# A change to a kernel

A Trainium2 kernel in raw Bass. Each change is traced through the code before it is run; then its result is given, and at the end why.

## The inputs

The reference program's inputs, by name, type and shape:

~~~text
x: float32 [12500, 96]
src: int32 [200000]
dst: int32 [200000]
edge_attr_32: float32 [200000, 32]
L1_gnn_W1_msg: float32 [96, 96]
L1_gnn_W1_edge: float32 [32, 96]
L1_gnn_W1_root: float32 [96, 96]
L1_gnn_b1: float32 [96]
L1_gnn_W2_msg: float32 [96, 96]
L1_gnn_W2_edge: float32 [32, 96]
L1_gnn_W2_root: float32 [96, 96]
L1_gnn_b2: float32 [96]
~~~

## The kernel

This version passes the check below. Parts that the changes do not touch are left out, as marked.

~~~python
from contextlib import ExitStack
import numpy as np
import concourse.bass as bass
from concourse import mybir
F32 = mybir.dt.float32
BF16 = mybir.dt.bfloat16
I32 = mybir.dt.int32
U32 = mybir.dt.uint32
ALU = mybir.AluOpType
ACT = mybir.ActivationFunctionType
AXIS = mybir.AxisListType
P = 128
N, D = 12500, 96
E, DE = 200000, 32
GRP = 4
GROUPS = -(-E // (P * GRP))
COLS = GROUPS * GRP
SLOTS = P * COLS
RING = 8
UNIT = 4
HOTS = 4
SCANS = 4
SWEEPS = -(-GROUPS // RING)
LAST = GROUPS - (SWEEPS - 1) * RING
W = GRP * P
TILES = -(-N // P)
LEFT = N - (TILES - 1) * P
CHUNK = 7
CHUNKS = TILES // CHUNK
NPAD = P * TILES
X = D + 2
WIDE = NPAD + P
BIG = float(np.finfo(np.float32).max)
EPS = 1e-5
SLOPE = 0.01
ROUNDS = 4
ARENA = 10112
BANK = 512
PREP_START = 3
PREP_ALL = 13
PREP_MAX = 17
assert CHUNK * CHUNKS == TILES and CHUNKS % 2 == 0 and RING == 2 * UNIT and UNIT < LAST < RING
assert 6 * COLS <= TILES * D and N < NPAD
def known(q):
    return isinstance(q, int)
def after(q, n):
    return q >= n if known(q) else True
def pipeline(engine, body, lag):
    first = 2 + lag + (2 + lag) % 2
    pairs = (CHUNKS - first - 1) // 2
# ... lines 51 to 57 left out
def has(k, lag):
    return 0 <= k - lag < CHUNKS if known(k) else True
def gnn(nc, x, srcs, cur, prev, nxt, cur_r, prev_r, eat, wm1, we1, wr1, b1, wm2, we2, wr2, b2, out):
    with ExitStack() as ctx:
        def sb(name, shape, dt=F32):
            return ctx.enter_context(nc.sbuf_tensor(name, shape, dt))
        def sem(name):
            return ctx.enter_context(nc.semaphore(name))
        def sems(name, of, slots=0):
            one = (lambda n: [sem(f"{n}_slot{s}") for s in range(slots)]) if slots else sem
            return {k: one(f"{name}_{k}") for k in of}
        flags = nc.dram_tensor("flags", (SLOTS,), F32).ap()
        tables = [nc.dram_tensor(f"table{r}", (NPAD, D), F32).ap() for r in range(ROUNDS)]
        comp = sb("comp", [X, WIDE])
# ... lines 72 to 74 left out
        cur_i, prev_i, next_i = (part[k].bitcast(I32) for k in range(3))
        hi_i, relf = prev_i, part[1]
        node1, startf, endf = part[3:6]
        row_cur, row_prev, row_flag = part[0].bitcast(I32), part[1].bitcast(I32), part[2]
        src_sb = sb("src_sb", [P, COLS], U32)
        meta = sb("meta", [P, 3, COLS], BF16)
        start_b = sb("start_b", [P, COLS], BF16)
        base = sb("base", [1, COLS], I32)
        node_base = sb("node_base", [1, TILES], I32)
        base_f = sb("base_f", [1, TILES])
        counts = sb("counts", [1, TILES])
        rows = sb("rows", [P, RING, GRP, X])
        arena = sb("arena", [P, ARENA])
        def carve(at, shape, dt=F32, parts=P):
            n = int(np.prod(shape[1:]))
            w = n if dt == F32 else n // 2
            v = arena[0:parts, at:at + w]
            v = v if dt == F32 else v.bitcast(dt)
            names = "abcd"[:len(shape) - 1]
            if len(names) > 1:
                v = v.rearrange(f"p ({' '.join(names)}) -> p {' '.join(names)}",
                                **{c: m for c, m in zip(names, shape[1:])})
            return v, at + w
        hot, at = carve(0, [P, HOTS, GRP, P])
        tile_hot, at2 = carve(at, [P, HOTS, GRP, TILES], BF16)
        fe, at = carve(at, [P, 2, UNIT * W])
        run, at = carve(at, [D, SCANS, W], parts=D)
        runT, at = carve(at, [P, SCANS, GRP, D])
        assert max(at, at2) <= ARENA
        win_c, at = carve(0, [P, 2, CHUNK, X])
        spread_c, at = carve(at, [P, 2, CHUNK, P])
        hbuf, at = carve(at, [P, 2, CHUNK, D])
        nout, at = carve(at, [P, 2, CHUNK, D])
        hT, at = carve(at, [D + 1, 2, CHUNK * P], parts=D + 1)
        tmp, at = carve(at, [P, CHUNK, D])
        win_f, at = carve(at, [X, 2, CHUNK, P], parts=X)
# ... lines 111 to 114 left out
        tile_at = sb("tile_at", [P, TILES])
        stats = sb("stats", [P, 2, CHUNK, 6])
        mv = sb("mv", [P, 2, CHUNK, 2])
        std = sb("std", [P, 2, CHUNK])
        rstd = sb("rstd", [P, 2, CHUNK])
        nbias = sb("nbias", [P, 2, CHUNK])
        eps = sb("eps", [P, 1])
        ident = sb("ident", [P, P])
        ident_b = sb("ident_b", [P, P], BF16)
        upto_b = sb("upto_b", [P, P], BF16)
        ones_b = sb("ones_b", [P, 1], BF16)
        iota_0 = sb("iota_0", [P, P])
        iota_1 = sb("iota_1", [P, P])
        iota_b = sb("iota_b", [P, P], BF16)
        wcat = sb("wcat", [D + 1, 2, 2 * D])
        we = sb("we", [P, 2, D])
        ps = ctx.enter_context(nc.psum_tensor("ps", [P, 8 * BANK], F32))
        WIN, ROWS, RUNT, COUNT = 0, 2 * BANK, 6 * BANK, 2 * BANK
        TRANS, PROD = 2 * BANK, 4 * BANK
        SPREAD = {0: (4 * BANK, 6 * BANK), 1: (0, 0), 2: (0, 0), 3: (4 * BANK, 6 * BANK)}
        LAG_SPREAD = {0: 1, 1: 0, 2: 0, 3: 1}
        LAG_PROD = {1: 2, 2: 2}
        LAGS = {0: 1, 1: 3, 2: 3, 3: 1}
        POOL_HOTS = {0: 2, 1: 7, 2: 5, 3: 4}
        rounds, sums, maxima, projected = range(ROUNDS), (0, 1), (2, 3), (1, 2)
# ... lines 140 to 142 left out
        const, xpad = sem("constants_made"), sem("x_padding_made")
        pool_go, dve_go = sem("pool_goes_on"), sem("dve_goes_on")
        prep, dveinit, cleared = sem("prep_steps"), sem("dve_init"), sem("comp_cleared")
        ranked = sem("ranks_in_psum")
        landed = {r: [sem(f"rows_landed_{r}_slot{k}") for k in range(RING)] for r in rounds}
        fe_in = sems("flags_and_edge_features_in", maxima, 2)
        ids_ready = sem("node_ids_in_rows")
        hot_ready, picked = sems("onehots_ready", rounds), sems("window_ready", rounds)
        folded = sems("window_in_comp", rounds)
        tile_ready, counted = sem("tile_onehots_ready"), sem("segments_counted")
        count_steps = sem("count_steps")
        rows_ps, scanned = sems("rows_in_psum", maxima), sems("scanned", maxima)
        runT_ps, runT_sb = sems("running_transposed", maxima), sems("running_in_sbuf", maxima)
        wins = sems("windows_copied", rounds)
        win_ps, win_sb = sems("windows_transposed", rounds), sems("windows_in_sbuf", rounds)
        spread_1h, spread_ps = sems("spread_onehots_of_pool", rounds), sems("nodes_in_psum", rounds)
        spread_1h_dve = sems("spread_onehots_of_dve", [r for r in rounds if POOL_HOTS[r] < CHUNK])
        rel_ready, stepA = sems("node_rel_ready", rounds), sems("node_steps", rounds)
# ... lines 161 to 163 left out
        prod, root_sb = sems("products_ready", projected), sems("root_ready", projected)
# ... lines 165 to 167 left out
        STEPS = {0: 4, 1: 2, 2: 2, 3: 3}
        READ = {0: 3, 1: 1, 2: 1, 3: 1}
        def table_view(t, q):
            return t[bass.ds(q * (CHUNK * P), CHUNK * P), :].rearrange("(t p) d -> p t d", p=P)
        def chunk(buffer, q):
            return buffer[:, bass.ds(q * (CHUNK * D), CHUNK * D)].rearrange("p (t d) -> p t d", t=CHUNK)
        def sweeps(engine, body):
            body(0, RING)
            with engine.Fori(1, SWEEPS - 1) as i:
                body(i, RING)
            body(SWEEPS - 1, LAST)
        def numbers(engine, ap):
            return nc.values_load_multi_w_load_instructions(
                ap, engines=[engine], min_val=0, max_val=NPAD,
                skip_runtime_bounds_check_because="ranks are below the count of nodes")[1]
        block = ctx.enter_context(nc.Block())
        @block.sync
        def _(sp):
            sp.wait_ge(xpad, 1)
            def load_x(g):
                t0, t1 = 2 * CHUNK * g, min(2 * CHUNK * (g + 1), TILES - 1)
                sp.dma_start(xs[:, t0 * D:t1 * D].rearrange("p (t d) -> p t d", d=D),
                             x[t0 * P:t1 * P, :].rearrange("(t p) d -> p t d", p=P)).then_inc(s_x[g], 16)
                if t1 == TILES - 1:
                    sp.dma_start(xs[0:LEFT, t1 * D:], x[t1 * P:N, :]).then_inc(s_x[g], 16)
# ... lines 193 to 206 left out
            def store_table(r):
                with sp.Fori(0, CHUNKS // 2) as i:
                    for s in range(2):
                        if r == 0:
                            sp.wait_ge(stepA[0], (i * 2 + s) * STEPS[0] + READ[0])
                        else:
                            sp.wait_ge(out_sb[r], i * 2 + (s + 1))
                        sp.dma_start(table_view(tables[r + 1], i * 2 + s), nout[:, s]).then_inc(tstored[r + 1][s], 16)
            def load_units(r):
                def unit(i, u, n):
                    if after(i, 1):
                        sp.wait_ge(scanned[r], i * RING + (u * UNIT - UNIT))
                    at = bass.ds(i * (RING * W) + u * UNIT * W, n * W)
                    sp.dma_start(fe[0:D, u, 0:n * W],
                                 flags[at].rearrange("(a n) -> a n", a=1).to_broadcast([D, n * W])).then_inc(fe_in[r][u], 16)
                    sp.dma_start(fe[D:P, u, 0:n * W], eat[:, at]).then_inc(fe_in[r][u], 16)
# ... lines 223 to 242 left out
            with sp.Fori(0, CHUNKS - 1) as q:
                sp.wait_ge(stepA[3], q * STEPS[3] + STEPS[3])
                sp.dma_start(table_view(out, q), chunk(xs, q)).then_inc(out_stored, 16)
            sp.wait_ge(stepA[3], CHUNKS * STEPS[3])
            t0 = TILES - CHUNK
            sp.dma_start(out[t0 * P:(TILES - 1) * P, :].rearrange("(t p) d -> p t d", p=P),
                         xs[:, t0 * D:(TILES - 1) * D].rearrange("p (t d) -> p t d", d=D)).then_inc(out_stored, 16)
            sp.dma_start(out[(TILES - 1) * P:N, :], xs[0:LEFT, (TILES - 1) * D:]).then_inc(out_stored, 16)
            sp.wait_ge(out_stored, 16 * (CHUNKS + 1))
        @block.gpsimd
        def _(pool):
            pool.memset(ident[:], 0.0).then_inc(const, 1)
            pool.memset(ident_b[:], 0.0).then_inc(const, 1)
            pool.memset(upto_b[:], 1.0).then_inc(const, 1)
            pool.memset(ones_b[:], 1.0).then_inc(const, 1)
            pool.wait_ge(const, 4)
            for eye in (ident, ident_b):
                pool.affine_select(out=eye[:], in_=eye[:], compare_op=ALU.not_equal, fill=1.0, base=0,
                                   pattern=[[-1, P]], channel_multiplier=1).then_inc(const, 1)
            pool.affine_select(out=upto_b[:], in_=upto_b[:], compare_op=ALU.is_ge, fill=0.0, base=0,
                               pattern=[[1, P]], channel_multiplier=-1).then_inc(const, 1)
            pool.wait_ge(const, 7)
            pool.affine_select(out=upto_b[:], in_=upto_b[:], compare_op=ALU.is_gt, fill=0.0, base=0,
                               pattern=[[0, P]], channel_multiplier=1).then_inc(const, 1)
            for to, w, step, first in ((iota_0, P, 1, 0), (iota_1, P, 1, 1), (iota_b, P, 1, 0), (tile_at, TILES, P, 0)):
                pool.iota(to[:], pattern=[[step, w]], base=first, channel_multiplier=0,
                          allow_small_or_imprecise_dtypes=True).then_inc(const, 1)
            pool.memset(comp[:], 0.0).then_inc(cleared, 1)
            pool.wait_ge(s_src, 16)
            for r in range(ROUNDS):
                for s in range(2):
                    pool.wait_ge(tstored[r][s], 16 * (CHUNKS // 2))
                used = picked[r] if r in sums else rows_ps[r]
                for g in range(GROUPS):
                    if g >= RING:
                        pool.wait_ge(used, g - RING + 1)
                    for j in range(GRP):
                        c = g * GRP + j
                        pool.indirect_dma_start(rows[:, g % RING, j, 0:D], None, tables[r][:, :],
                                                bass.IndirectOffsetOnAxis(src_sb[:, c:c + 1], 0)
                                                ).then_inc(landed[r][g % RING], 16)
                pool.wait_ge(folded[r], COLS)
                def spread(k, s):
                    if not has(k, 0):
                        return
                    pool.wait_ge(rel_ready[r], k + 1)
                    if after(k, 2):
                        pool.wait_ge(spread_ps[r], k - 1)
                    pool.sem_inc(pool_go, 1)
                    for j in range(POOL_HOTS[r]):
                        pool.tensor_scalar(spread_c[:, s, j, :], iota_1[:, :], rel_c[:, s, j:j + 1],
                                           None, ALU.is_equal).then_inc(spread_1h[r], 1)
                pipeline(pool, spread, 0)
        @block.scalar
        def _(act):
# ... lines 298 to 303 left out
            def deviation(k, q, s):
                act.wait_ge(aggr_done[k], q * CHUNK + CHUNK)
                if after(q, 2):
                    act.wait_ge(rstd_done[k], q - 1)
                act.activation(std[:, s], mv[:, s, :, 1], ACT.Sqrt, bias=eps[:, 0:1]).then_inc(std_done[k], 1)
            def norm(k, q, s):
                act.wait_ge(nbias_done[k], q + 1)
                if after(q, 2):
                    if k == 0:
                        act.wait_ge(tstored[0][s], (q // 2) * 16)
                    else:
                        act.wait_ge(ht_ps[1], q - 1)
                for j in range(CHUNK):
                    m = act.activation(hbuf[:, s, j, :], xs[:, bass.ds(q * (CHUNK * D) + j * D, D)], ACT.Relu,
                                       bias=nbias[:, s, j:j + 1], scale=rstd[:, s, j:j + 1])
                m.then_inc(normed[k], 1)
            for q in range(CHUNKS + 1):
                if q < CHUNKS:
                    deviation(0, q, q % 2)
                if q:
                    norm(0, q - 1, (q - 1) % 2)
            for r in range(ROUNDS):
                def stage_ids(i, n):
                    for j in range(n):
                        g = i * RING + j
                        if after(i, 1):
                            act.wait_ge(picked[0], g - (RING - 1))
                        act.copy(rows[:, j, :, D + 1], node1[:, bass.ds(i * (RING * GRP) + j * GRP, GRP)]
                                 ).then_inc(ids_ready, 1)
                def copy_running(g, slot):
                    act.wait_ge(runT_ps[r], g + 1)
                    if after(g, SCANS):
                        act.wait_ge(picked[r], g - (SCANS - 1))
                    act.copy(runT[:, slot % SCANS].rearrange("p k d -> p (k d)"),
                             ps[:, RUNT + slot % 2 * BANK:RUNT + slot % 2 * BANK + GRP * D]).then_inc(runT_sb[r], 1)
                def windows(g, slot):
                    act.wait_ge(picked[r], g + 1)
                    for j, at in enumerate(numbers(act.engine, base[0:1, bass.ds(g * GRP, GRP)])):
                        if not (known(g) and g == 0 and j == 0):
                            act.wait_ge(folded[r], g * GRP + j)
                        act.copy(comp[0:D, bass.ds(at, P)], ps[0:D, WIN + slot % 2 * BANK + j * P:WIN + slot % 2 * BANK + (j + 1) * P]
                                 ).then_inc(folded[r], 1)
                def extract(i, n):
                    for j in range(n):
                        g = i * RING + j
                        if after(g, 1):
                            copy_running(g - 1, j - 1)
                        if after(g, 2):
                            windows(g - 2, j - 2)
                if r == 0:
                    act.wait_ge(prep, PREP_ALL)
                    sweeps(act, stage_ids)
                elif r in maxima:
                    sweeps(act, extract)
                    copy_running(GROUPS - 1, LAST - 1)
                    windows(GROUPS - 2, LAST - 2)
                    windows(GROUPS - 1, LAST - 1)
                act.wait_ge(folded[r], COLS)
                if r == 0:
                    act.wait_ge(count_steps, 4)
                def windows_of(k, s):
                    w = X if r == 0 else D
                    starts = numbers(act.engine, node_base[0:1, bass.ds(k * CHUNK, CHUNK)])
                    if after(k, 2):
                        act.wait_ge(win_ps[r], k - 1)
                    for j, at in enumerate(starts):
                        act.copy(win_f[0:w, s, j, :], comp[0:w, bass.ds(at, P)]).then_inc(wins[r], 1)
                def stage_rel(k, s):
                    if after(k, 2):
                        act.wait_ge(spread_1h[r], (k - 1) * POOL_HOTS[r])
                        if r in spread_1h_dve:
                            act.wait_ge(spread_1h_dve[r], (k - 1) * (CHUNK - POOL_HOTS[r]))
                    act.copy(rel_c[:, s], node_rel[:, bass.ds(k * CHUNK, CHUNK)]).then_inc(rel_ready[r], 1)
                def nodes(k, s):
                    if known(k) and k == 0:
                        if r:
                            stage_rel(0, 0)
                        windows_of(0, 0)
                    if has(k, 0):
                        act.wait_ge(win_ps[r], k + 1)
                        if after(k, 2):
                            act.wait_ge(spread_ps[r], k - 1)
                        w = X if r == 0 else D
                        act.copy(win_c[:, s, :, 0:w], ps[:, 0:CHUNK * P].rearrange("p (t c) -> p t c", c=P)[:, :, 0:w]
                                 ).then_inc(win_sb[r], 1)
                    if r in projected and has(k, LAG_PROD[r] + 1):
                        q, qs = k - LAG_PROD[r] - 1, (s + LAG_PROD[r] + 1) % 2
                        act.wait_ge(prod[r], q + 1)
                        if after(q, 2):
                            act.wait_ge(tstored[r + 1][qs], (q - qs) * 8)
                        pv = ps[:, PROD:PROD + CHUNK * 256].rearrange("p (t c) -> p t c", c=256)
                        act.copy(nout[:, qs], pv[:, :, 0:D]).then_inc(out_sb[r], 1)
                        rv = pv[:, :, D:2 * D]
                        if known(q) and q == CHUNKS - 1:
                            act.wait_ge(prod[r], CHUNKS + 1)
                            rv = ps[:, SPREAD[r][qs]:SPREAD[r][qs] + CHUNK * P].rearrange("p (t c) -> p t c", c=P)[:, :, 0:D]
                        act.copy(chunk(root, q), rv).then_inc(root_sb[r], 1)
                    if r == 1 and has(k, 1):
                        deviation(1, k - 1, 1 - s)
                    if not known(k) or k + 1 < CHUNKS:
                        if r:
                            stage_rel(k + 1, 1 - s)
                        windows_of(k + 1, 1 - s)
                    if r == 1 and has(k, 1):
                        norm(1, k - 1, 1 - s)
                pipeline(act, nodes, LAGS[r])
        @block.tensor
        def _(pe):
            pe.wait_ge(const, 12)
            pe.wait_ge(prep, PREP_START)
            for a in range(0, COLS, BANK):
                b = min(a + BANK, COLS)
                pe.matmul(ps[:, a:b], upto_b[:, :], start_b[:, a:b], start=True, stop=True)
            for a in range(0, COLS, BANK):
                b = min(a + BANK, COLS)
                m = pe.matmul(ps[0:1, 4 * BANK + a:4 * BANK + b], ones_b[:, :], start_b[:, a:b], start=True, stop=True)
            m.then_inc(ranked, 1)
            for r in range(ROUNDS):
                def sum_windows(i, n):
                    w = X if r == 0 else D
                    for j in range(n):
                        g = i * RING + j
                        pe.wait_ge(hot_ready[r], g + 1)
                        if r == 0:
                            pe.wait_ge(ids_ready, g + 1)
                        pe.wait_ge(landed[r][j], i * (16 * GRP) + 16 * GRP)
                        if after(g, 2):
                            pe.wait_ge(folded[r], g * GRP - GRP)
                        at = WIN + j % 2 * BANK
                        for k in range(GRP):
                            m = pe.matmul(ps[0:w, at + k * P:at + (k + 1) * P], rows[:, j, k, 0:w], hot[:, j % HOTS, k, :],
                                          start=True, stop=True)
                        m.then_inc(picked[r], 1)
                        if r == 0:
                            pe.wait_ge(tile_ready, g + 1)
                            last = known(g) and g == GROUPS - 1
                            pe.matmul(ps[0:1, COUNT:COUNT + GRP * TILES], ones_b[:, :],
                                      tile_hot[:, j % HOTS].rearrange("p k t -> p (k t)"),
                                      start=(known(g) and g == 0), stop=last, skip_group_check=True).then_inc(counted, 1)
                def rows_of(i, g, slot):
                    u, q = slot // UNIT, slot % UNIT
                    if q == 0:
                        pe.wait_ge(fe_in[r][u], i * 32 + 32)
                    pe.wait_ge(landed[r][slot], i * (16 * GRP) + 16 * GRP)
                    if after(g, 2):
                        pe.wait_ge(scanned[r], g - 1)
                    at = ROWS + slot % 2 * BANK
                    pe.matmul(ps[0:D, at:at + W], we[D:P, r - 2, :], fe[D:P, u, q * W:(q + 1) * W], start=True, stop=False)
                    for k in range(GRP):
                        m = pe.matmul(ps[0:D, at + k * P:at + (k + 1) * P], rows[:, slot, k, 0:D], ident[:, :],
                                      start=False, stop=(k == GRP - 1))
                    m.then_inc(rows_ps[r], 1)
                def back(g, slot):
                    pe.wait_ge(scanned[r], g + 1)
                    if after(g, 2):
                        pe.wait_ge(runT_sb[r], g - 1)
                    for k in range(GRP):
                        at = RUNT + slot % 2 * BANK + k * D
                        m = pe.transpose(ps[:, at:at + D], run[:, slot % SCANS, k * P:(k + 1) * P], ident[0:D, 0:D])
                    m.then_inc(runT_ps[r], 1)
                def pick(g, slot):
                    pe.wait_ge(runT_sb[r], g + 1)
                    pe.wait_ge(hot_ready[r], g + 1)
                    if after(g, 2):
                        pe.wait_ge(folded[r], g * GRP - GRP)
                    for k in range(GRP):
                        at = WIN + slot % 2 * BANK + k * P
                        m = pe.matmul(ps[0:D, at:at + P], runT[:, slot % SCANS, k, :], hot[:, slot % HOTS, k, :],
                                      start=True, stop=True)
                    m.then_inc(picked[r], 1)
                def max_windows(i, n):
                    for j in range(n):
                        g = i * RING + j
                        rows_of(i, g, j)
                        if after(g, 1):
                            back(g - 1, j - 1)
                        if after(g, 2):
                            pick(g - 2, j - 2)
                if r in sums:
                    pe.wait_ge(prep, PREP_ALL)
                    sweeps(pe, sum_windows)
                else:
                    if r == 2:
                        pe.wait_ge(s_w, 16 * 8)
                    sweeps(pe, max_windows)
                    back(GROUPS - 1, LAST - 1)
                    pick(GROUPS - 2, LAST - 2)
                    pick(GROUPS - 1, LAST - 1)
                pe.wait_ge(folded[r], COLS)
                w = X if r == 0 else D
                lag = LAG_SPREAD[r]
                def nodes(k, s):
                    if has(k, 0):
                        pe.wait_ge(wins[r], k * CHUNK + CHUNK)
                        if after(k, 1):
                            pe.wait_ge(win_sb[r], k)
                            if lag == 0:
                                pe.wait_ge(stepA[r], (k - 1) * STEPS[r] + READ[r])
                        for j in range(CHUNK):
                            m = pe.transpose(ps[:, j * P:j * P + w], win_f[0:w, s, j, :], ident[0:w, 0:w])
                        m.then_inc(win_ps[r], 1)
                    if r in projected and has(k, LAG_PROD[r]):
                        q, qs = k - LAG_PROD[r], (s + LAG_PROD[r]) % 2
                        if r == 1:
                            pe.wait_ge(normed[1], q + 1)
                        else:
                            pe.wait_ge(stepA[2], q * STEPS[2] + STEPS[2])
                        if after(q, 1):
                            pe.wait_ge(ht_sb[r], q)
                        for j in range(CHUNK):
                            m = pe.transpose(ps[0:D, TRANS + j * P:TRANS + (j + 1) * P], hbuf[:, qs, j, :], ident[:, :])
                        m.then_inc(ht_ps[r], 1)
                    if has(k, lag):
                        q, qs = k - lag, (s + lag) % 2
                        pe.wait_ge(win_sb[r], q + 1)
                        pe.wait_ge(spread_1h[r], q * POOL_HOTS[r] + POOL_HOTS[r])
                        if r in spread_1h_dve:
                            pe.wait_ge(spread_1h_dve[r], q * (CHUNK - POOL_HOTS[r]) + (CHUNK - POOL_HOTS[r]))
                        if lag and after(q, 2):
                            pe.wait_ge(stepA[r], (q - 2) * STEPS[r] + READ[r])
                        at_spread = SPREAD[r][qs]
                        for j in range(CHUNK):
                            m = pe.matmul(ps[:, at_spread + j * P:at_spread + j * P + w], spread_c[:, qs, j, :],
                                          win_c[:, qs, j, 0:w], start=True, stop=True)
                        m.then_inc(spread_ps[r], 1)
                    if r in projected and has(k, LAG_PROD[r]):
                        q, qs = k - LAG_PROD[r], (s + LAG_PROD[r]) % 2
                        pe.wait_ge(ht_sb[r], q + 1)
                        if after(q, 1):
                            pe.wait_ge(root_sb[r], q)
                        elif r == 1:
                            pe.wait_ge(s_w, 16 * 8)
                        last = known(q) and q == CHUNKS - 1
                        cols = D if last else 2 * D
                        for j in range(CHUNK):
                            m = pe.matmul(ps[:, PROD + 256 * j:PROD + 256 * j + cols], hT[:, qs, j * P:(j + 1) * P],
                                          wcat[:, r - 1, 0:cols], start=True, stop=True)
                        m.then_inc(prod[r], 1)
                        if last:
                            pe.wait_ge(stepA[r], q * STEPS[r] + READ[r])
                            at_spread = SPREAD[r][qs]
                            for j in range(CHUNK):
                                m = pe.matmul(ps[:, at_spread + j * P:at_spread + j * P + D], hT[:, qs, j * P:(j + 1) * P],
                                              wcat[:, r - 1, D:2 * D], start=True, stop=True)
                            m.then_inc(prod[r], 1)
                pipeline(pe, nodes, LAGS[r])
        @block.vector
        def _(dve):
            steps = [0]
            def step(ins):
                steps[0] += 1
                ins.then_inc(prep, 1)
                dve.wait_ge(prep, steps[0])
# ... lines 557 to 579 left out
            for q in range(CHUNKS + 1):
                if q < CHUNKS:
                    if q % 2 == 0:
                        dve.wait_ge(s_x[q // 2], 32 if q == CHUNKS - 2 else 16)
                    stats_of(0, q, q % 2)
                if q:
# ... lines 586 to 597 left out
            tot = ps[0:1, 4 * BANK:4 * BANK + COLS]
            dve.wait_ge(const, 12)
            step(dve.tensor_tensor_scan(incl, iota_1[0:1, 0:1].to_broadcast([1, COLS]), tot, 0.0, ALU.mult, ALU.add))
            step(dve.tensor_tensor(incl, incl, tot, ALU.subtract))
            step(dve.scalar_tensor_tensor(base[:], incl, -1.0, startf[0:1], ALU.add, ALU.add))
            step(dve.scalar_tensor_tensor(node1, cur_i, 1.0, startf, ALU.add, ALU.mult))
            step(dve.memset(rows[:, :, :, D], 1.0))
            assert steps[0] == PREP_ALL
            for r in range(ROUNDS):
                def hots(g, slot):
                    if after(g, HOTS):
                        dve.wait_ge(picked[r], g - (HOTS - 1))
                    at = bass.ds(g * GRP, GRP)
                    rel = meta[:, 0 if r in sums else 2, at].unsqueeze(2).to_broadcast([P, GRP, P])
                    ids = iota_b[:, :].unsqueeze(1).to_broadcast([P, GRP, P])
                    dve.tensor_tensor(hot[:, slot % HOTS], ids, rel, ALU.is_equal).then_inc(hot_ready[r], 1)
                    if r == 0:
                        if after(g, HOTS):
                            dve.wait_ge(counted, g - (HOTS - 1))
                        tile = meta[:, 1, at].unsqueeze(2).to_broadcast([P, GRP, TILES])
                        ids = iota_b[:, 0:TILES].unsqueeze(1).to_broadcast([P, GRP, TILES])
                        dve.tensor_tensor(tile_hot[:, slot % HOTS], ids, tile, ALU.is_equal).then_inc(tile_ready, 1)
                def fold(g, slot):
                    w = X if r == 0 else D
                    dve.wait_ge(picked[r], g + 1)
                    for j, at in enumerate(numbers(dve.engine, base[0:1, bass.ds(g * GRP, GRP)])):
                        if not (known(g) and g * GRP + j == 0):
                            dve.wait_ge(folded[r], g * GRP + j)
                        win = comp[0:w, bass.ds(at, P)]
                        of = WIN + slot % 2 * BANK + j * P
                        dve.tensor_tensor(win, win, ps[0:w, of:of + P], ALU.add).then_inc(folded[r], 1)
                def scan(i, g, slot):
                    if slot % UNIT == 0:
                        dve.wait_ge(fe_in[r][slot // UNIT], i * 32 + 32)
                    dve.wait_ge(rows_ps[r], g + 1)
                    if after(g, SCANS):
                        dve.wait_ge(runT_ps[r], g - (SCANS - 1))
                    if known(g) and g == 0:
                        initial = 0.0
                    else:
                        dve.wait_ge(scanned[r], g)
                        initial = run[:, (slot - 1) % SCANS, W - 1:W]
                    q = slot % UNIT
                    dve.tensor_tensor_scan(run[:, slot % SCANS], fe[0:D, slot // UNIT, q * W:(q + 1) * W],
                                           ps[0:D, ROWS + slot % 2 * BANK:ROWS + slot % 2 * BANK + W], initial,
                                           ALU.min, ALU.max).then_inc(scanned[r], 1)
                def add_windows(i, n):
                    for j in range(n):
                        g = i * RING + j
                        if not (known(g) and g + 2 >= GROUPS):
                            hots(g + 2, j + 2)
                        fold(g, j)
                def run_maxima(i, n):
                    for j in range(n):
                        g = i * RING + j
                        scan(i, g, j)
                        hots(g, j)
                for s in range(2):
                    dve.wait_ge(tstored[r][s], 16 * (CHUNKS // 2))
                if r in sums:
                    hots(0, 0)
                    hots(1, 1)
                if r == 0:
                    dve.wait_ge(s_next, 16)
                    step(dve.tensor_tensor(endf, cur_i, next_i, ALU.not_equal))
                    step(dve.tensor_tensor(relf, relf, endf, ALU.mult))
                    step(dve.scalar_tensor_tensor(relf, endf, -1.0, relf, ALU.add, ALU.add))
                    step(dve.tensor_copy(meta[:, 2, :], relf))
                    assert steps[0] == PREP_MAX
                    dve.wait_ge(cleared, 1)
                if r == 1:
                    dve.wait_ge(wins[0], TILES)
                    dve.memset(comp[0:D, :], 0.0).then_inc(cleared, 1)
                    dve.wait_ge(cleared, 2)
                    dve.wait_ge(s_row, 32)
                    dve.tensor_tensor(row_flag, row_cur, row_prev, ALU.not_equal).then_inc(flag_row, 1)
                    dve.wait_ge(flag_row, 1)
                    dve.tensor_scalar(row_flag, row_flag, -2.0, 1.0, ALU.mult, ALU.add).then_inc(flag_row, 1)
                    dve.wait_ge(flag_row, 2)
                    dve.tensor_scalar(row_flag, row_flag, BIG, None, ALU.mult).then_inc(flag_row, 1)
                sweeps(dve, add_windows if r in sums else run_maxima)
                if r == 0:
                    dve.wait_ge(counted, GROUPS)
                    count = ps[0:1, COUNT:COUNT + GRP * TILES].rearrange("p (k t) -> p t k", k=GRP)
                    dve.tensor_reduce(counts[:], count, AXIS.X, ALU.add).then_inc(count_steps, 1)
                    dve.wait_ge(count_steps, 1)
                    dve.tensor_tensor_scan(base_f[:], iota_1[0:1, 0:1].to_broadcast([1, TILES]), counts[:], 0.0,
                                           ALU.mult, ALU.add).then_inc(count_steps, 1)
                    dve.wait_ge(count_steps, 2)
                    dve.tensor_tensor(base_f[:], base_f[:], counts[:], ALU.subtract).then_inc(count_steps, 1)
                    dve.wait_ge(count_steps, 3)
                    dve.tensor_copy(node_base[:], base_f[:]).then_inc(count_steps, 1)
                dve.wait_ge(folded[r], COLS)
                lag = LAG_SPREAD[r]
                if r in projected:
                    dve.memset(hT[D:D + 1], 1.0).then_inc(dve_go, 1)
                def spread_of(k, s):
                    dve.wait_ge(rel_ready[r], k + 1)
                    if after(k, 2):
                        dve.wait_ge(spread_ps[r], k - 1)
                    for j in range(POOL_HOTS[r], CHUNK):
                        dve.tensor_scalar(spread_c[:, s, j, :], iota_1[:, :], rel_c[:, s, j:j + 1],
                                          None, ALU.is_equal).then_inc(spread_1h_dve[r], 1)
                def nodes(k, s):
                    if r == 0 and has(k, 0):
                        dve.wait_ge(win_sb[0], k + 1)
                        if after(k, 2):
                            dve.wait_ge(spread_1h[0], (k - 1) * POOL_HOTS[0])
                            dve.wait_ge(spread_1h_dve[0], (k - 1) * (CHUNK - POOL_HOTS[0]))
                        at = bass.ds(k * CHUNK, CHUNK)
                        dve.tensor_tensor(rel_c[:, s], win_c[:, s, :, D + 1], tile_at[:, at],
                                          ALU.subtract).then_inc(rel_ready[0], 1)
                        dve.tensor_tensor(node_rel[:, at], win_c[:, s, :, D + 1], tile_at[:, at],
                                          ALU.subtract).then_inc(dve_go, 1)
                    if r in projected and has(k, LAG_PROD[r]):
                        q, qs = k - LAG_PROD[r], (s + LAG_PROD[r]) % 2
# ... lines 714 to 731 left out
                    def a(ins, done):
                        ins.then_inc(stepA[r], 1)
                        if done < n:
                            dve.wait_ge(stepA[r], q * n + done)
# ... lines 736 to 765 left out
_INS = ["x", "srcs", "cur", "prev", "nxt", "cur_r", "prev_r", "eat", "W1_msg", "W1_edge", "W1_root", "b1",
        "W2_msg", "W2_edge", "W2_root", "b2"]
def kernel(x, src, dst, edge_attr_32, L1_gnn_W1_msg, L1_gnn_W1_edge, L1_gnn_W1_root, L1_gnn_b1,
# ... lines 769 to 771 left out
    def by_batch(v):
        return np.ascontiguousarray(v.reshape(COLS, P).T)
# ... lines 774 to 783 left out
    for name, value in zip(_INS, values):
        a = np.ascontiguousarray(value)
        arrays[f"in_{name}"] = a
        args.append(nc.dram_tensor(f"in_{name}", a.shape, mybir.dt.from_np(a.dtype), kind="ExternalInput").ap())
    args.append(nc.dram_tensor("out_0", (N, D), F32, kind="ExternalOutput").ap())
# ... lines 789 to 792 left out
~~~

## The check

Each version is built for the chip and then run in the instruction-level simulator with its race detector on. The run must end, and the outputs must be finite and agree with the reference within bounds. A version can fail by a data race, a semaphore race, a deadlock, NaN or inf, wrong values, a read of memory that it has not written, or a refusal by the build. The simulator fills memory that was never written with NaN and refuses most reads of bytes that still belong to an earlier tile.

## Change 1, to the kernel above

~~~diff
--- before.py
+++ after.py
@@ -18,7 +18,9 @@
 SLOTS = P * COLS
 RING = 8
 UNIT = 4
-HOTS = 4
+HOTS = {0: 8, 1: 8, 2: 4, 3: 4}
+AHEAD = 6
+BANKS = 4
 SCANS = 4
 SWEEPS = -(-GROUPS // RING)
 LAST = GROUPS - (SWEEPS - 1) * RING
@@ -29,7 +31,7 @@
 CHUNKS = TILES // CHUNK
 NPAD = P * TILES
 X = D + 2
-WIDE = NPAD + P
+WIDE = NPAD + W
 BIG = float(np.finfo(np.float32).max)
 EPS = 1e-5
 SLOPE = 0.01
@@ -37,8 +39,8 @@
 ARENA = 10112
 BANK = 512
 PREP_START = 3
-PREP_ALL = 13
-PREP_MAX = 17
+PREP_ALL = 14
+PREP_MAX = 18
 assert CHUNK * CHUNKS == TILES and CHUNKS % 2 == 0 and RING == 2 * UNIT and UNIT < LAST < RING
 assert 6 * COLS <= TILES * D and N < NPAD
 def known(q):
@@ -78,7 +80,6 @@
         row_cur, row_prev, row_flag = part[0].bitcast(I32), part[1].bitcast(I32), part[2]
         src_sb = sb("src_sb", [P, COLS], U32)
         meta = sb("meta", [P, 3, COLS], BF16)
-        start_b = sb("start_b", [P, COLS], BF16)
         base = sb("base", [1, COLS], I32)
         node_base = sb("node_base", [1, TILES], I32)
         base_f = sb("base_f", [1, TILES])
@@ -95,9 +96,10 @@
                 v = v.rearrange(f"p ({' '.join(names)}) -> p {' '.join(names)}",
                                 **{c: m for c, m in zip(names, shape[1:])})
             return v, at + w
-        hot, at = carve(0, [P, HOTS, GRP, P])
-        tile_hot, at2 = carve(at, [P, HOTS, GRP, TILES], BF16)
-        fe, at = carve(at, [P, 2, UNIT * W])
+        start_b, _ = carve(0, [P, COLS], BF16)
+        hot, at2 = carve(0, [P, HOTS[0], GRP, P])
+        tile_hot, at2 = carve(at2, [P, HOTS[0], GRP, TILES], BF16)
+        fe, at = carve(HOTS[2] * GRP * P, [P, 2, UNIT * W])
         run, at = carve(at, [D, SCANS, W], parts=D)
         runT, at = carve(at, [P, SCANS, GRP, D])
         assert max(at, at2) <= ARENA
@@ -119,17 +121,18 @@
         rstd = sb("rstd", [P, 2, CHUNK])
         nbias = sb("nbias", [P, 2, CHUNK])
         eps = sb("eps", [P, 1])
+        zero = sb("zero", [P, 1])
         ident = sb("ident", [P, P])
         ident_b = sb("ident_b", [P, P], BF16)
         upto_b = sb("upto_b", [P, P], BF16)
         ones_b = sb("ones_b", [P, 1], BF16)
-        iota_0 = sb("iota_0", [P, P])
         iota_1 = sb("iota_1", [P, P])
         iota_b = sb("iota_b", [P, P], BF16)
         wcat = sb("wcat", [D + 1, 2, 2 * D])
         we = sb("we", [P, 2, D])
         ps = ctx.enter_context(nc.psum_tensor("ps", [P, 8 * BANK], F32))
-        WIN, ROWS, RUNT, COUNT = 0, 2 * BANK, 6 * BANK, 2 * BANK
+        WIN = (0, BANK, 4 * BANK, 5 * BANK)
+        ROWS, RUNT, COUNT = 2 * BANK, 6 * BANK, 2 * BANK
         TRANS, PROD = 2 * BANK, 4 * BANK
         SPREAD = {0: (4 * BANK, 6 * BANK), 1: (0, 0), 2: (0, 0), 3: (4 * BANK, 6 * BANK)}
         LAG_SPREAD = {0: 1, 1: 0, 2: 0, 3: 1}
@@ -148,7 +151,7 @@
         fe_in = sems("flags_and_edge_features_in", maxima, 2)
         ids_ready = sem("node_ids_in_rows")
         hot_ready, picked = sems("onehots_ready", rounds), sems("window_ready", rounds)
-        folded = sems("window_in_comp", rounds)
+        folded, zeroed = sems("window_in_comp", rounds), sems("window_zeroed", rounds)
         tile_ready, counted = sem("tile_onehots_ready"), sem("segments_counted")
         count_steps = sem("count_steps")
         rows_ps, scanned = sems("rows_in_psum", maxima), sems("scanned", maxima)
@@ -176,9 +179,9 @@
             with engine.Fori(1, SWEEPS - 1) as i:
                 body(i, RING)
             body(SWEEPS - 1, LAST)
-        def numbers(engine, ap):
+        def numbers(engine, ap, top=NPAD):
             return nc.values_load_multi_w_load_instructions(
-                ap, engines=[engine], min_val=0, max_val=NPAD,
+                ap, engines=[engine], min_val=0, max_val=top,
                 skip_runtime_bounds_check_because="ranks are below the count of nodes")[1]
         block = ctx.enter_context(nc.Block())
         @block.sync
@@ -264,9 +267,10 @@
             pool.wait_ge(const, 7)
             pool.affine_select(out=upto_b[:], in_=upto_b[:], compare_op=ALU.is_gt, fill=0.0, base=0,
                                pattern=[[0, P]], channel_multiplier=1).then_inc(const, 1)
-            for to, w, step, first in ((iota_0, P, 1, 0), (iota_1, P, 1, 1), (iota_b, P, 1, 0), (tile_at, TILES, P, 0)):
+            for to, w, step, first in ((iota_1, P, 1, 1), (iota_b, P, 1, 0), (tile_at, TILES, P, 0)):
                 pool.iota(to[:], pattern=[[step, w]], base=first, channel_multiplier=0,
                           allow_small_or_imprecise_dtypes=True).then_inc(const, 1)
+            pool.memset(zero[:], 0.0).then_inc(const, 1)
             pool.memset(comp[:], 0.0).then_inc(cleared, 1)
             pool.wait_ge(s_src, 16)
             for r in range(ROUNDS):
@@ -281,7 +285,7 @@
                         pool.indirect_dma_start(rows[:, g % RING, j, 0:D], None, tables[r][:, :],
                                                 bass.IndirectOffsetOnAxis(src_sb[:, c:c + 1], 0)
                                                 ).then_inc(landed[r][g % RING], 16)
-                pool.wait_ge(folded[r], COLS)
+                pool.wait_ge(folded[r], GROUPS)
                 def spread(k, s):
                     if not has(k, 0):
                         return
@@ -323,6 +327,11 @@
                 if q:
                     norm(0, q - 1, (q - 1) % 2)
             for r in range(ROUNDS):
+                def clear(g, slot):
+                    if after(g, BANKS):
+                        act.wait_ge(folded[r], g - (BANKS - 1))
+                    w, at = X if r == 0 else D, WIN[slot % BANKS]
+                    act.copy(ps[0:w, at:at + W], zero[0:w, 0:1].to_broadcast([w, W])).then_inc(zeroed[r], 1)
                 def stage_ids(i, n):
                     for j in range(n):
                         g = i * RING + j
@@ -330,6 +339,10 @@
                             act.wait_ge(picked[0], g - (RING - 1))
                         act.copy(rows[:, j, :, D + 1], node1[:, bass.ds(i * (RING * GRP) + j * GRP, GRP)]
                                  ).then_inc(ids_ready, 1)
+                        clear(g, j)
+                def clear_windows(i, n):
+                    for j in range(n):
+                        clear(i * RING + j, j)
                 def copy_running(g, slot):
                     act.wait_ge(runT_ps[r], g + 1)
                     if after(g, SCANS):
@@ -338,11 +351,11 @@
                              ps[:, RUNT + slot % 2 * BANK:RUNT + slot % 2 * BANK + GRP * D]).then_inc(runT_sb[r], 1)
                 def windows(g, slot):
                     act.wait_ge(picked[r], g + 1)
-                    for j, at in enumerate(numbers(act.engine, base[0:1, bass.ds(g * GRP, GRP)])):
-                        if not (known(g) and g == 0 and j == 0):
-                            act.wait_ge(folded[r], g * GRP + j)
-                        act.copy(comp[0:D, bass.ds(at, P)], ps[0:D, WIN + slot % 2 * BANK + j * P:WIN + slot % 2 * BANK + (j + 1) * P]
-                                 ).then_inc(folded[r], 1)
+                    at, = numbers(act.engine, base[0:1, bass.ds(g * GRP, 1)])
+                    if not (known(g) and g == 0):
+                        act.wait_ge(folded[r], g)
+                    of = WIN[slot % BANKS]
+                    act.copy(comp[0:D, bass.ds(at, W)], ps[0:D, of:of + W]).then_inc(folded[r], 1)
                 def extract(i, n):
                     for j in range(n):
                         g = i * RING + j
@@ -350,15 +363,27 @@
                             copy_running(g - 1, j - 1)
                         if after(g, 2):
                             windows(g - 2, j - 2)
+                        if not (known(g) and g + 2 >= GROUPS):
+                            clear(g + 2, j + 2)
+                if r:
+                    act.wait_ge(win_sb[r - 1], CHUNKS)
+                    act.wait_ge(stepA[r - 1], CHUNKS * STEPS[r - 1])
+                    if r - 1 in projected:
+                        act.wait_ge(root_sb[r - 1], CHUNKS)
                 if r == 0:
                     act.wait_ge(prep, PREP_ALL)
+                    act.wait_ge(const, 12)
                     sweeps(act, stage_ids)
-                elif r in maxima:
+                elif r == 1:
+                    sweeps(act, clear_windows)
+                else:
+                    clear(0, 0)
+                    clear(1, 1)
                     sweeps(act, extract)
                     copy_running(GROUPS - 1, LAST - 1)
                     windows(GROUPS - 2, LAST - 2)
                     windows(GROUPS - 1, LAST - 1)
-                act.wait_ge(folded[r], COLS)
+                act.wait_ge(folded[r], GROUPS)
                 if r == 0:
                     act.wait_ge(count_steps, 4)
                 def windows_of(k, s):
@@ -418,6 +443,10 @@
                 b = min(a + BANK, COLS)
                 m = pe.matmul(ps[0:1, 4 * BANK + a:4 * BANK + b], ones_b[:, :], start_b[:, a:b], start=True, stop=True)
             m.then_inc(ranked, 1)
+            def window_places(g, slot):
+                at = WIN[slot % BANKS]
+                offs = numbers(pe.engine, base[0:1, bass.ds(g * GRP + 1, GRP - 1)], W - P)
+                return [slice(at, at + P)] + [bass.ds(off + at, P) for off in offs]
             for r in range(ROUNDS):
                 def sum_windows(i, n):
                     w = X if r == 0 else D
@@ -427,18 +456,17 @@
                         if r == 0:
                             pe.wait_ge(ids_ready, g + 1)
                         pe.wait_ge(landed[r][j], i * (16 * GRP) + 16 * GRP)
-                        if after(g, 2):
-                            pe.wait_ge(folded[r], g * GRP - GRP)
-                        at = WIN + j % 2 * BANK
-                        for k in range(GRP):
-                            m = pe.matmul(ps[0:w, at + k * P:at + (k + 1) * P], rows[:, j, k, 0:w], hot[:, j % HOTS, k, :],
-                                          start=True, stop=True)
+                        places = window_places(g, j)
+                        pe.wait_ge(zeroed[r], g + 1)
+                        for k, at in enumerate(places):
+                            m = pe.matmul(ps[0:w, at], rows[:, j, k, 0:w], hot[:, j % HOTS[r], k, :],
+                                          start=(k == 0), stop=(k == GRP - 1), skip_group_check=True)
                         m.then_inc(picked[r], 1)
                         if r == 0:
                             pe.wait_ge(tile_ready, g + 1)
                             last = known(g) and g == GROUPS - 1
                             pe.matmul(ps[0:1, COUNT:COUNT + GRP * TILES], ones_b[:, :],
-                                      tile_hot[:, j % HOTS].rearrange("p k t -> p (k t)"),
+                                      tile_hot[:, j % HOTS[r]].rearrange("p k t -> p (k t)"),
                                       start=(known(g) and g == 0), stop=last, skip_group_check=True).then_inc(counted, 1)
                 def rows_of(i, g, slot):
                     u, q = slot // UNIT, slot % UNIT
@@ -464,12 +492,11 @@
                 def pick(g, slot):
                     pe.wait_ge(runT_sb[r], g + 1)
                     pe.wait_ge(hot_ready[r], g + 1)
-                    if after(g, 2):
-                        pe.wait_ge(folded[r], g * GRP - GRP)
-                    for k in range(GRP):
-                        at = WIN + slot % 2 * BANK + k * P
-                        m = pe.matmul(ps[0:D, at:at + P], runT[:, slot % SCANS, k, :], hot[:, slot % HOTS, k, :],
-                                      start=True, stop=True)
+                    places = window_places(g, slot)
+                    pe.wait_ge(zeroed[r], g + 1)
+                    for k, at in enumerate(places):
+                        m = pe.matmul(ps[0:D, at], runT[:, slot % SCANS, k, :], hot[:, slot % HOTS[r], k, :],
+                                      start=(k == 0), stop=(k == GRP - 1), skip_group_check=True)
                     m.then_inc(picked[r], 1)
                 def max_windows(i, n):
                     for j in range(n):
@@ -489,7 +516,7 @@
                     back(GROUPS - 1, LAST - 1)
                     pick(GROUPS - 2, LAST - 2)
                     pick(GROUPS - 1, LAST - 1)
-                pe.wait_ge(folded[r], COLS)
+                pe.wait_ge(folded[r], GROUPS)
                 w = X if r == 0 else D
                 lag = LAG_SPREAD[r]
                 def nodes(k, s):
@@ -602,30 +629,32 @@
             step(dve.scalar_tensor_tensor(base[:], incl, -1.0, startf[0:1], ALU.add, ALU.add))
             step(dve.scalar_tensor_tensor(node1, cur_i, 1.0, startf, ALU.add, ALU.mult))
             step(dve.memset(rows[:, :, :, D], 1.0))
+            by_group = base[:].rearrange("a (g k) -> a g k", k=GRP)
+            step(dve.tensor_tensor(by_group[:, :, 1:GRP], by_group[:, :, 1:GRP],
+                                   by_group[:, :, 0:1].to_broadcast([1, GROUPS, GRP - 1]), ALU.subtract))
             assert steps[0] == PREP_ALL
             for r in range(ROUNDS):
                 def hots(g, slot):
-                    if after(g, HOTS):
-                        dve.wait_ge(picked[r], g - (HOTS - 1))
+                    if after(g, HOTS[r]):
+                        dve.wait_ge(picked[r], g - (HOTS[r] - 1))
                     at = bass.ds(g * GRP, GRP)
                     rel = meta[:, 0 if r in sums else 2, at].unsqueeze(2).to_broadcast([P, GRP, P])
                     ids = iota_b[:, :].unsqueeze(1).to_broadcast([P, GRP, P])
-                    dve.tensor_tensor(hot[:, slot % HOTS], ids, rel, ALU.is_equal).then_inc(hot_ready[r], 1)
+                    dve.tensor_tensor(hot[:, slot % HOTS[r]], ids, rel, ALU.is_equal).then_inc(hot_ready[r], 1)
                     if r == 0:
-                        if after(g, HOTS):
-                            dve.wait_ge(counted, g - (HOTS - 1))
+                        if after(g, HOTS[r]):
+                            dve.wait_ge(counted, g - (HOTS[r] - 1))
                         tile = meta[:, 1, at].unsqueeze(2).to_broadcast([P, GRP, TILES])
                         ids = iota_b[:, 0:TILES].unsqueeze(1).to_broadcast([P, GRP, TILES])
-                        dve.tensor_tensor(tile_hot[:, slot % HOTS], ids, tile, ALU.is_equal).then_inc(tile_ready, 1)
+                        dve.tensor_tensor(tile_hot[:, slot % HOTS[r]], ids, tile, ALU.is_equal).then_inc(tile_ready, 1)
                 def fold(g, slot):
                     w = X if r == 0 else D
                     dve.wait_ge(picked[r], g + 1)
-                    for j, at in enumerate(numbers(dve.engine, base[0:1, bass.ds(g * GRP, GRP)])):
-                        if not (known(g) and g * GRP + j == 0):
-                            dve.wait_ge(folded[r], g * GRP + j)
-                        win = comp[0:w, bass.ds(at, P)]
-                        of = WIN + slot % 2 * BANK + j * P
-                        dve.tensor_tensor(win, win, ps[0:w, of:of + P], ALU.add).then_inc(folded[r], 1)
+                    at, = numbers(dve.engine, base[0:1, bass.ds(g * GRP, 1)])
+                    if not (known(g) and g == 0):
+                        dve.wait_ge(folded[r], g)
+                    win, of = comp[0:w, bass.ds(at, W)], WIN[slot % BANKS]
+                    dve.tensor_tensor(win, win, ps[0:w, of:of + W], ALU.add).then_inc(folded[r], 1)
                 def scan(i, g, slot):
                     if slot % UNIT == 0:
                         dve.wait_ge(fe_in[r][slot // UNIT], i * 32 + 32)
@@ -644,8 +673,8 @@
                 def add_windows(i, n):
                     for j in range(n):
                         g = i * RING + j
-                        if not (known(g) and g + 2 >= GROUPS):
-                            hots(g + 2, j + 2)
+                        if not (known(g) and g + AHEAD >= GROUPS):
+                            hots(g + AHEAD, j + AHEAD)
                         fold(g, j)
                 def run_maxima(i, n):
                     for j in range(n):
@@ -655,8 +684,8 @@
                 for s in range(2):
                     dve.wait_ge(tstored[r][s], 16 * (CHUNKS // 2))
                 if r in sums:
-                    hots(0, 0)
-                    hots(1, 1)
+                    for g in range(AHEAD):
+                        hots(g, g)
                 if r == 0:
                     dve.wait_ge(s_next, 16)
                     step(dve.tensor_tensor(endf, cur_i, next_i, ALU.not_equal))
@@ -687,7 +716,7 @@
                     dve.tensor_tensor(base_f[:], base_f[:], counts[:], ALU.subtract).then_inc(count_steps, 1)
                     dve.wait_ge(count_steps, 3)
                     dve.tensor_copy(node_base[:], base_f[:]).then_inc(count_steps, 1)
-                dve.wait_ge(folded[r], COLS)
+                dve.wait_ge(folded[r], GROUPS)
                 lag = LAG_SPREAD[r]
                 if r in projected:
                     dve.memset(hT[D:D + 1], 1.0).then_inc(dve_go, 1)
~~~

### Trace

1. The hunks, in order.
   - Constants: `HOTS` becomes a dict of 8, 8, 4, 4. `AHEAD = 6`, `BANKS = 4`, `WIDE = NPAD + W`, and the PREP totals grow by one.
   - `start_b` moves into the arena at word 0. `hot` and `tile_hot` get 8 slots, and `fe` is placed at `HOTS[2] * GRP * P`.
   - `zero` is new and `iota_0` goes. `WIN` becomes four banks: 0, 1, 4, 5.
   - New semaphores `zeroed[r]`. `numbers` takes `top`.
   - Pool: `const` sequence, `folded` total is now GROUPS.
   - ACT: `clear` zeroes a window bank; `windows` copies 512 columns; new waits at round starts.
   - PE: `window_places`, with four matmuls into one bank, three of them at register-held columns.
   - DVE: `base` made relative inside a group, wider `fold`, one-hots six groups ahead.

2. Sizes. E=200000 gives GROUPS=391, COLS=1564, SWEEPS=49, LAST=7, TILES=98. In arena words, `start_b` is 0..782, `hot` 0..4096 and `tile_hot` 4096..5664. `fe` is 2048..6144, `run` ends at 8192, `runT` at 9728, below 10112. `comp` grows 384 words a partition (1536 B), while `start_b` (3128 B) and `iota_0` (512 B) leave. Net space shrinks.

3. Does `const` still add up to 12? Four memsets, two eyes, two `upto_b`, three iotas and `zero` make 12. PE and DVE wait for 12, and ACT gains `act.wait_ge(const, 12)` before its first `clear`. So `zero` is written before it is read.

4. Is `start_b` clobbered before PE reads it? Its bytes overlap `hot` slots 0 and 1 and `win_c`. The preparation's printed arena writer is `norm` into `hbuf`, words 3164..4508. The first `hots(0, 0)` follows `tot`, which reads the output of the matmuls that read `start_b`. DVE's wait on `ranked` is in an omitted line. That the scan of `tot` follows those matmuls does not depend on this change.

5. Larger `hot` against other arena tenants. Slots 4..7 (2048..4096) now meet `spread_c` (1372..3164) and `hbuf`, and `tile_hot` meets `hbuf` and `nout` (4508..5852).
   - Round 0: DVE waits for both `tstored[0][s]` in full before `hots`, so the stores out of `hbuf` have landed.
   - Round 1: both `tstored[1][s]` come first. They follow the round 0 node work that read `spread_c`.
   - Leaving round 0: Pool waits `folded[r], GROUPS`, which needs every `picked`. DVE waits `counted, GROUPS` before its later `nout` writes, and ACT waits `count_steps, 4`.
   - `fe` in round 2 overlaps round 1's slots 4..7, but it already overlapped `hbuf` and `nout` of round 1's node phase, which begins only after those slots are consumed. The SP lines are partly omitted.

6. Relative bases. `by_group[:, :, 1:GRP]` minus the column 0 broadcast: column 0 is not written, and output and first input coincide element by element. Values are below 2^24, exact in fp32. The step raises `prep` to 14. ACT and PE wait `PREP_ALL`; DVE's `step` waits for itself. Only offset 0 of a group is then used as an absolute place, and only offsets 1..3 as relative ones.

7. Can an offset leave the bank? A column holds 128 slots, so consecutive bases differ by at most 128. Offsets are therefore at most 128, 256, 384, and 384 + 128 = 512 ends exactly at the bank. `W - P` is 384, the declared top. No gap arises between windows, for each begins no later than the previous one's end.

8. Does one group sum correctly? Matmul k=0 has `start=True`, the rest False. Per the Trainium skill's PSUM page, the start clears the bits of the whole bank over the written quadrants but leaves data. A later matmul adds where the bit is set and overwrites where it is clear. Overlaps thus add, and new columns are written. Columns past the last window keep ACT's zeros, so `fold` reads no stale numbers. The count matmul and `ROWS` use other banks, so no foreign start clears these bits. Without the clear the tail would be stale; `pe.wait_ge(zeroed[r], g + 1)` closes that.

9. Maxima rounds copy rather than add. A segment's one-hot is set only at its end, since `relf` is -1 elsewhere. In an overlap the earlier window holds 0 and the sum gives the later value, as overwriting did. The next group begins at its own base and overwrites the trailing zeros; `act.wait_ge(folded[r], g)` keeps the order. The largest end fits NPAD + 512 = WIDE.

10. Bank reuse. `clear(4)` waits `folded >= 1`, so group 0 is drained. A middle g=100 waits 97, and group 96 used the same bank. PE dropped its `folded` wait, but `zeroed` carries it. Negative slots: `windows(g - 2, -2)` gives -2 % 4 = 2, matching g=8i-2. In `extract`, `clear(g + 2)` waits `folded >= g - 1`, which the preceding `windows(g - 2)` delivers, so there is no self-lock.

11. Loop ends. `hots(g + 6)` runs 6..13 first, then up to 383+6=389, and g=384 makes 390; 385 onward stop. Round 0 at g=2: `hots(8)` waits `picked >= 1` and `counted >= 1`, both reached without anything after `fold(1)`. `stage_ids` at g=4 waits for `folded >= 1`; of the counts that `stage_ids` raises, PE's group 0 needs only ids 1 and zeroed 1. No cycle. `extract` clears up to 390 at g=388.

12. Round starts: can `clear` strike node-phase PSUM? Banks 0, 1 hold transposes and spreads; banks 4, 5 hold spreads or products. ACT waits `win_sb`, then `stepA` in full, then `root_sb` for rounds 1 and 2, covering the last extra product in bank 0 or 1. At r=0 it waits `PREP_ALL`, after DVE's prep reads. In the other direction, node transposes wait `folded[r], GROUPS`. DVE's last `stepA` is partly omitted, but its total matches the waits printed for SP and PE.

13. Operand legality. The ACT write to PSUM is fp32 from a broadcast SBUF column; `fold` has one PSUM input. A matmul output at a register-held column is new; each stays in one bank. PE loads three numbers a group where DVE loaded four. Whether the builder accepts a register-held matmul output is not shown, and the Trainium skill does not say.

14. Weighing. No certain fault is found. The riskiest new access is the set of overlapping matmuls into a bank zeroed by ACT, closed by `act.wait_ge(folded[r], g - (BANKS - 1))` and `pe.wait_ge(zeroed[r], g + 1)`. Remaining doubt lies in omitted lines and the builder's view of the dynamic output. The forecast is that the version passes.

Verdict before the run: it passes the check (chance of passing: 82 in 100).

### Result

The version passed the check.

## Why change 1 passed

A near version failed with a data race:

~~~text
RaceCondition: Single-core race (core 0)
WRITE(ps) without proper synchronization with prior op READ(ps) which is Activation instruction #1014, but this WRITE is only synchronized with Activation instructions through #1013.
Prior Instruction I-21666 : ACT TensorCopy wait:S[nodes_in_psum_0]>=12 out=[dt.float32@arena_set+686:[[10112, 128], [1, 686]]] in=[dt.float32@ps_set:[[4096, 128], [128, 7], [1, 98]]]  update:S[windows_in_sbuf_0]++1
Current Instruction I-21667 : ACT TensorCopy out=[dt.float32@ps_set:[[4096, 96], [1, 512]]] in=[dt.float32@zero_set:[[1, 96], [0, 512]]]  update:S[window_zeroed_1]++1
  F
~~~

From that version to this one:

~~~diff
--- before.py
+++ after.py
@@ -366,4 +366,9 @@
                         if not (known(g) and g + 2 >= GROUPS):
                             clear(g + 2, j + 2)
+                if r:
+                    act.wait_ge(win_sb[r - 1], CHUNKS)
+                    act.wait_ge(stepA[r - 1], CHUNKS * STEPS[r - 1])
+                    if r - 1 in projected:
+                        act.wait_ge(root_sb[r - 1], CHUNKS)
                 if r == 0:
                     act.wait_ge(prep, PREP_ALL)
~~~

The place where the near version broke was the hand-over from one round's node phase to the next round's window sums. `clear` is a new ACT write to `ps`, and `clear(0, 0)` waits on no `folded`, because `after(g, BANKS)` is false for g below 4.

The near version lacked the five lines that begin with `if r:`. Its message names ACT #1014, the round 0 copy into `win_c` that updates `windows_in_sbuf_0`. The wait for 12 marks it as k=13, the last of 14 chunks. It reads seven windows of 98 columns, 128 apart, so columns 0 to 865, in banks 0 and 1. The next ACT instruction updates `window_zeroed_1` and writes 512 columns from column 0. Both are on ACT, yet the message reports synchronization only "through #1013". The rule comes from the message: program order on ACT does not count as completion there.

`act.wait_ge(win_sb[r - 1], CHUNKS)` orders that pair. The `stepA` wait covers DVE's reads of spread results, and `root_sb` covers ACT's own product reads before rounds 2 and 3. No run shows those two as separately needed. The kernel before the change had no ACT zero-write to windows, so the pair did not exist.

On a chip. No chip run of this version is shown, and a pass in the simulator leaves that open.

The trace in hindsight. Step 12 decided it: it asked whether `clear` can strike node-phase PSUM and closed that with `win_sb`, `stepA` and `root_sb`, the lines the near version lacked. It did not note that the first reader is ACT itself. Step 14 called other accesses riskiest, the overlapping matmuls, though the near run broke at the round start.

One phrase of step 12 is false: "the last extra product in bank 0 or 1". Seven outputs of 96 columns, 128 apart from column 0, reach column 863, so they lie in banks 0 and 1 both.

The result settles step 13's doubt about the builder and the register-held matmul output. Step 4 (DVE's wait on `ranked`), step 5 (SP lines) and step 12 (DVE's last `stepA`) rested partly on left-out lines.

To carry over. When an engine gains a write to PSUM at the start of a round, check that it waits for the last reads of those banks by the previous phase, its own reads included, since the checker did not accept ACT's program order as completion.
